# A change to a kernel

A Trainium2 kernel in Tile. Each change is traced through the code before it is run; then its result is given, and at the end why.

## The reference

~~~python
import numpy as np
import jax
import jax.numpy as jnp
def _softmax(x, axis=-1):
    return jax.nn.softmax(x, axis=axis)
def _gelu(x):
    return jax.nn.gelu(x, approximate=True)
def _silu(x):
    return jax.nn.silu(x)
def _sigmoid(x):
    return jax.nn.sigmoid(x)
def _layernorm(x, axis=-1, eps=1e-5):
    m = jnp.mean(x, axis=axis, keepdims=True)
    v = jnp.var(x, axis=axis, keepdims=True)
    return (x - m) / jnp.sqrt(v + eps)
def _scatter_add(tgt, idx, src, axis=0):
    return tgt.at[idx].add(src)
def _segment_sum(src, seg, n):
    return jax.ops.segment_sum(src, seg, n)
kernel_name = 'mk_gnn_resnorm_d1_gnn_768_125b85'
def setup_inputs(seed: int = 0):
    np.random.seed(seed)
    _w = jnp.asarray
    def _rec_inputs():
        import jax
        import jax.numpy as jnp
        _gk = jax.random.key(seed)
        x = -0.000364 + 1 * jax.random.normal(jax.random.fold_in(_gk, 1), (10000, 768), jnp.float32)
        _s = jax.random.randint(jax.random.fold_in(_gk, 2), (80000,), 0, 10000, jnp.int32)
        _d = jax.random.randint(jax.random.fold_in(_gk, 3), (80000,), 0, 10000, jnp.int32)
        _loop = jnp.arange(10000, dtype=jnp.int32)
        src = jnp.concatenate([_s, _d, _loop])
        dst = jnp.concatenate([_d, _s, _loop])
        _o = jnp.argsort(dst, stable=True)
        src = src[_o]
        dst = dst[_o]
        return x, src, dst
    x, src, dst = _rec_inputs()
    def _L0_gnn_setup():
        import jax, jax.numpy as jnp
        import numpy as np
        N_NODES = 20000
        N_EDGES = 160000
        IN_DIM = 768
        HID = 256
        HEADS = 4
        OUT_DIM = 768
        LN_EPS = 1e-05
        def _add_self_loops(edge_index, n):
            loop = jnp.arange(n, dtype=edge_index.dtype)
            return jnp.concatenate([edge_index, jnp.stack([loop, loop])], axis=1)
        def gat_conv(x, edge_index, W, a_src, a_dst, bias, heads, out_ch, concat):
            n = x.shape[0]
            ei = _add_self_loops(edge_index, n)
            src, dst = (ei[0], ei[1])
            xl = (x @ W).reshape(n, heads, out_ch)
            alpha_src = jnp.einsum('nhc,hc->nh', xl, a_src)
            alpha_dst = jnp.einsum('nhc,hc->nh', xl, a_dst)
            e = jax.nn.leaky_relu(alpha_src[src] + alpha_dst[dst], 0.2)
            m = jax.ops.segment_max(e, dst, num_segments=n)
            e = jnp.exp(e - m[dst])
            s = jax.ops.segment_sum(e, dst, num_segments=n)
            alpha = e / (s[dst] + 1e-16)
            msg = xl[src] * alpha[:, :, None]
            out = jax.ops.segment_sum(msg, dst, num_segments=n)
            out = out.reshape(n, heads * out_ch) if concat else out.mean(axis=1)
            return out + bias
        def layer_norm(x, g, b):
            mu = jnp.mean(x, axis=-1, keepdims=True)
            var = jnp.var(x, axis=-1, keepdims=True)
            return (x - mu) * jax.lax.rsqrt(var + LN_EPS) * g + b
        key = jax.random.key(seed)
        ks = jax.random.split(key, 16)
        s = 0.02
        HC = HID * HEADS
        return {'x': jax.random.normal(ks[0], (N_NODES, IN_DIM), jnp.float32), 'edge_index': jax.random.randint(ks[1], (2, N_EDGES), 0, N_NODES, jnp.int64 if jax.config.jax_enable_x64 else jnp.int32), 'W1': jax.random.normal(ks[2], (IN_DIM, HC), jnp.float32) * s, 'a_src1': jax.random.normal(ks[3], (HEADS, HID), jnp.float32) * s, 'a_dst1': jax.random.normal(ks[4], (HEADS, HID), jnp.float32) * s, 'b1': jnp.zeros((HC,), jnp.float32), 'g1': jnp.ones((HC,), jnp.float32), 'be1': jnp.zeros((HC,), jnp.float32), 'Wr1': jax.random.normal(ks[5], (IN_DIM, HC), jnp.float32) * s, 'br1': jnp.zeros((HC,), jnp.float32), 'W2': jax.random.normal(ks[6], (HC, OUT_DIM), jnp.float32) * s, 'a_src2': jax.random.normal(ks[7], (1, OUT_DIM), jnp.float32) * s, 'a_dst2': jax.random.normal(ks[8], (1, OUT_DIM), jnp.float32) * s, 'b2': jnp.zeros((OUT_DIM,), jnp.float32), 'g2': jnp.ones((OUT_DIM,), jnp.float32), 'be2': jnp.zeros((OUT_DIM,), jnp.float32), 'Wr2': jax.random.normal(ks[9], (HC, OUT_DIM), jnp.float32) * s, 'br2': jnp.zeros((OUT_DIM,), jnp.float32)}
    _L0_gnn_all = _L0_gnn_setup()
    _L0_gnn_in = {k: v for k, v in _L0_gnn_all.items() if k in ('W1', 'a_src1', 'a_dst1', 'b1', 'g1', 'be1', 'Wr1', 'br1', 'W2', 'a_src2', 'a_dst2', 'b2', 'g2', 'be2', 'Wr2', 'br2', )}
    del _L0_gnn_all
    return {
        "x": x,
        "src": src,
        "dst": dst,
        "L0_gnn_W1": _L0_gnn_in["W1"],
        "L0_gnn_a_src1": _L0_gnn_in["a_src1"],
        "L0_gnn_a_dst1": _L0_gnn_in["a_dst1"],
        "L0_gnn_b1": _L0_gnn_in["b1"],
        "L0_gnn_g1": _L0_gnn_in["g1"],
        "L0_gnn_be1": _L0_gnn_in["be1"],
        "L0_gnn_Wr1": _L0_gnn_in["Wr1"],
        "L0_gnn_br1": _L0_gnn_in["br1"],
        "L0_gnn_W2": _L0_gnn_in["W2"],
        "L0_gnn_a_src2": _L0_gnn_in["a_src2"],
        "L0_gnn_a_dst2": _L0_gnn_in["a_dst2"],
        "L0_gnn_b2": _L0_gnn_in["b2"],
        "L0_gnn_g2": _L0_gnn_in["g2"],
        "L0_gnn_be2": _L0_gnn_in["be2"],
        "L0_gnn_Wr2": _L0_gnn_in["Wr2"],
        "L0_gnn_br2": _L0_gnn_in["br2"],
    }
def reference(x, src, dst, L0_gnn_W1, L0_gnn_a_src1, L0_gnn_a_dst1, L0_gnn_b1, L0_gnn_g1, L0_gnn_be1, L0_gnn_Wr1, L0_gnn_br1, L0_gnn_W2, L0_gnn_a_src2, L0_gnn_a_dst2, L0_gnn_b2, L0_gnn_g2, L0_gnn_be2, L0_gnn_Wr2, L0_gnn_br2):
    import jax
    import jax.numpy as jnp
    def _L0_gnn_ref(x, edge_index, W1, a_src1, a_dst1, b1, g1, be1, Wr1, br1, W2, a_src2, a_dst2, b2, g2, be2, Wr2, br2):
        import jax, jax.numpy as jnp
        import numpy as np
        N_NODES = 20000
        N_EDGES = 160000
        IN_DIM = 768
        HID = 256
        HEADS = 4
        OUT_DIM = 768
        LN_EPS = 1e-05
        def _add_self_loops(edge_index, n):
            loop = jnp.arange(n, dtype=edge_index.dtype)
            return jnp.concatenate([edge_index, jnp.stack([loop, loop])], axis=1)
        def gat_conv(x, edge_index, W, a_src, a_dst, bias, heads, out_ch, concat):
            n = x.shape[0]
            ei = _add_self_loops(edge_index, n)
            src, dst = (ei[0], ei[1])
            xl = (x @ W).reshape(n, heads, out_ch)
            alpha_src = jnp.einsum('nhc,hc->nh', xl, a_src)
            alpha_dst = jnp.einsum('nhc,hc->nh', xl, a_dst)
            e = jax.nn.leaky_relu(alpha_src[src] + alpha_dst[dst], 0.2)
            m = jax.ops.segment_max(e, dst, num_segments=n)
            e = jnp.exp(e - m[dst])
            s = jax.ops.segment_sum(e, dst, num_segments=n)
            alpha = e / (s[dst] + 1e-16)
            msg = xl[src] * alpha[:, :, None]
            out = jax.ops.segment_sum(msg, dst, num_segments=n)
            out = out.reshape(n, heads * out_ch) if concat else out.mean(axis=1)
            return out + bias
        def layer_norm(x, g, b):
            mu = jnp.mean(x, axis=-1, keepdims=True)
            var = jnp.var(x, axis=-1, keepdims=True)
            return (x - mu) * jax.lax.rsqrt(var + LN_EPS) * g + b
        h0 = x
        h = gat_conv(x, edge_index, W1, a_src1, a_dst1, b1, HEADS, HID, True)
        h = layer_norm(h, g1, be1)
        h = jax.nn.relu(h)
        h = h + (h0 @ Wr1 + br1)
        h1 = h
        h = gat_conv(h, edge_index, W2, a_src2, a_dst2, b2, 1, OUT_DIM, False)
        h = layer_norm(h, g2, be2)
        h = h + (h1 @ Wr2 + br2)
        return h
    edge_index = jnp.stack([src, dst])
    x = _layernorm(x + _L0_gnn_ref(x, edge_index, L0_gnn_W1, L0_gnn_a_src1, L0_gnn_a_dst1, L0_gnn_b1, L0_gnn_g1, L0_gnn_be1, L0_gnn_Wr1, L0_gnn_br1, L0_gnn_W2, L0_gnn_a_src2, L0_gnn_a_dst2, L0_gnn_b2, L0_gnn_g2, L0_gnn_be2, L0_gnn_Wr2, L0_gnn_br2), axis=-1)
    return x
~~~

## The kernel

This version passes the check below. Parts that the changes do not touch are left out, as marked.

~~~python
import itertools
import math
from contextlib import ExitStack, contextmanager
import concourse.bass as bass
import concourse.tile as tile
from concourse import mybir
from concourse._compat import with_exitstack
from concourse.bass import ds
from concourse.masks import make_identity
F32 = mybir.dt.float32
I32 = mybir.dt.int32
BF16 = mybir.dt.bfloat16
AF = mybir.ActivationFunctionType
OP = mybir.AluOpType
AX = mybir.AxisListType
P = 128
BANK = 512
# ... lines 18 to 25 left out
G = 4
RING1 = 29
RING2 = 41
LEAD = 3
QUAD = 32
# ... lines 31 to 50 left out
def gnn_kernel(ctx, tc, x, x_cols, src, dst, src_col, dst_col, W1, a_src1, a_dst1, b1, g1, be1, Wr1, br1,
# ... lines 52 to 56 left out
    C1, C2 = H1 * DH1, H2 * DH2
    R1, R2 = C1 + 2 * H1 + 1, C2 + 2 * H2
    NT = -(-N // P)
    NP = NT * P
    NCH = src_col.shape[1]
    NA = dst.shape[0] // (P * P)
    CAPS = slot_counts(N, n_edges)
    SLOTS = CAPS
    TURNS = list(range(NT - 1, -1, -2))
    TURNS += sorted(set(range(NT)) - set(TURNS))
    FIRST, TOTAL = [0] * NT, 0
    for t in TURNS:
        FIRST[t], TOTAL = TOTAL, TOTAL + SLOTS[t]
    WAVES = [(n - 1) // G for n in SLOTS]
    SINGLE = sum(n - G * w for n, w in zip(SLOTS, WAVES))
    COLUMN, ALONE, WAVE = [0] * TOTAL, [0] * NT, [0] * NT
    a = w = 0
    for t in TURNS:
        ALONE[t], WAVE[t], u = a, w, SLOTS[t] - G * WAVES[t]
# ... lines 76 to 78 left out
    PSUM = bass.MemoryType.PSUM
    K0, K1 = D0 // P, C1 // P
# ... lines 81 to 88 left out
    consts = ctx.enter_context(tc.tile_pool(name="consts", bufs=1))
    ps_big = ps_tr = None
    @contextmanager
    def psum_for_products():
        nonlocal ps_big, ps_tr
        with tc.tile_pool(name="ps_big", bufs=2, space=PSUM) as ps_big, \
                tc.tile_pool(name="ps_tr", bufs=2, space=PSUM) as ps_tr:
            yield
    ident = consts.tile([P, P], F32, name="ident")
# ... lines 98 to 103 left out
    slots = consts.tile([P, TOTAL], I32, name="slots")
    order = consts.tile([P, NT], I32, name="order")
    loops = consts.tile([P, NT], F32, name="loops")
    fits = consts.tile([1, 1], I32, name="fits")
    lift = consts.tile([P, 1], F32, name="lift")
# ... lines 109 to 131 left out
        p = (pool or ps_big).tile([P, 2 * BANK], F32, name="big")
# ... lines 133 to 158 left out
    def prepare():
        with tc.tile_pool(name="prep", bufs=1, side="right") as pool, \
                tc.tile_pool(name="prep2", bufs=2, side="right") as pool2:
# ... lines 162 to 175 left out
            last = pool.tile([P, NA], F32, name="last")
# ... lines 177 to 183 left out
            NB = NT + 1
# ... lines 185 to 189 left out
            at = pool.tile([P, NB], I32, name="at")
# ... lines 191 to 232 left out
            before = pool.tile([P, NT + 1, D], BF16, name="before")
# ... lines 234 to 376 left out
    def divided(small, h_, acc, total, bias, heads, dh):
        inv = small.tile([P, heads], F32, name="inv")
# ... lines 379 to 387 left out
    class Ring:
        def __init__(self, pool, table, row, size, own, index, more=0):
            self.table, self.size, self.own, self.issued, self.index = table, size, own, 0, index
            self.row = row
            self.rows = pool.tile([P, size, row + more], F32, name="ring")
        def fetch(self, upto):
            for q in range(self.issued, min(upto, TOTAL)):
                if q in self.own:
                    nc.sync.dma_start(self.slot(q)[:, :self.row],
                                      self.table[self.own[q] * P:(self.own[q] + 1) * P, :])
                elif q < self.size or self.own:
                    gather(self.slot(q)[:, :self.row], self.table[:, :], self.index(q))
                else:
                    gather(self.slot(q)[:, :self.row], self.table[:, :], self.index(q), bounds_check=NP - 1,
                           oob_is_err=False)
                self.issued = q + 1
        def slot(self, q):
            return self.rows[:, q % self.size, :]
        def parts(self, lo, hi):
# ... lines 407 to 411 left out
    def logits(small, ring, lo, hi, ad, heads, c, top=None):
# ... lines 413 to 437 left out
    def doubled(e, t):
        nc.vector.tensor_scalar(e[:, 0], e[:, 0], loops[:, TURNS[t]:TURNS[t] + 1], None, op0=OP.mult)
    def multiply(row, e, dh):
        for h in range(e.shape[1]):
            s = slice(h * dh, (h + 1) * dh)
            nc.scalar.activation(row[:, s], row[:, s], AF.Copy, scale=e[:, h:h + 1])
    def weigh(acc, row, e, dh, shared=False):
        if shared:
            c = e.shape[1] * dh
            nc.vector.tensor_add(acc[:, :c], acc[:, :c], row[:, :c])
            return
        for h in range(e.shape[1]):
            s = slice(h * dh, (h + 1) * dh)
            nc.vector.scalar_tensor_tensor(acc[:, s], row[:, s], e[:, h:h + 1], acc[:, s],
                                           op0=OP.mult, op1=OP.add)
    def attend_parts(small, ring, acc, h_, ad, bias, heads, dh, t, summed):
        c = heads * dh
        groups = -(-SLOTS[t] * 2 // ring.size)
        cuts = [FIRST[t] + SLOTS[t] * g // groups for g in range(groups + 1)]
        top = total = None
        nc.vector.memset(acc[:, :c], 0.0)
        for lo, hi in zip(cuts, cuts[1:]):
            e, new = logits(small, ring, lo, hi, ad, heads, c, top)
            if lo == FIRST[t]:
                doubled(e, t)
            part = small.tile([P, heads], F32, name="part")
            nc.vector.reduce_sum(part, e.rearrange("p k h -> p h k"), axis=AX.X)
            if top is not None:
                fade = small.tile([P, heads], F32, name="fade")
                nc.vector.tensor_sub(fade, top, new)
                nc.scalar.activation(fade, fade, AF.Exp)
                for h in range(heads):
                    s = slice(h * dh, (h + 1) * dh)
                    nc.vector.tensor_scalar(acc[:, s], acc[:, s], fade[:, h:h + 1], None, op0=OP.mult)
                nc.vector.tensor_mul(fade, total, fade)
                nc.vector.tensor_add(part, part, fade)
            top, total = new, part
            sums, m = summed(lo, e)
            for q in range(lo + m, hi):
                shared = q >= lo + m + (hi - lo - m) // 3
                if shared:
                    multiply(ring.slot(q), e[:, q - lo], dh)
                weigh(acc, ring.slot(q), e[:, q - lo], dh, shared=shared)
            nc.vector.tensor_add(acc[:, :c], acc[:, :c], sums[:, :c])
            ring.fetch(hi + ring.size)
# ... lines 483 to 485 left out
    def deviation(small, parts):
        st = small.tile([P, len(parts), 6], F32, name="st")
        for j, a in enumerate(parts):
# ... lines 489 to 494 left out
    def scaled(to, parts, mean_and_deviation, g, b):
        mean, inv = mean_and_deviation
        c = 0
        for a in parts:
            d = c + a.shape[1]
            nc.vector.scalar_tensor_tensor(to[:, c:d], a, mean, g[:, c:d], op0=OP.subtract, op1=OP.mult)
            c = d
        nc.vector.reciprocal(inv, inv)
        nc.vector.scalar_tensor_tensor(to, to, inv, b, op0=OP.mult, op1=OP.add)
    def load(s, w):
        nc.sync.dma_start(s[:, :, :w.shape[1]], w.rearrange("(k p) n -> p k n", p=P))
    def spread_br1(pool, name):
        to = pool.tile([P, K1, P], F32, name=name)
        nc.vector.tensor_copy(to, br1_c[:, :, None].to_broadcast([P, K1, P]))
        return to
    wp = ctx.enter_context(tc.tile_pool(name="wp", bufs=1, side="right"))
    w2, wr1 = (wp.tile([P, k, n], F32, name=s) for s, k, n in (("w2", K1, R2), ("wr1", K0, C1)))
    with tc.tile_pool(name="w1", bufs=1) as w1p, tc.tile_pool(name="l1", bufs=2) as io, \
# ... lines 513 to 515 left out
        def load_x(t):
            if t < NT:
                xTs[t] = io.tile([P, K0, P], F32, name="xT", bufs=3)
# ... lines 519 to 528 left out
        nc.scalar.dma_start(table2[NP:NP + 1, :], none[:, C1 - C2:C1 + 2 * H2])
        b1_b = w1p.tile([P, R1], F32, name="none")[:, :C1]
        nc.scalar.dma_start(b1_b, bass.AP(tensor=b1.tensor, offset=b1.offset, ap=[[0, P], [1, C1]]))
        def weight_steps():
            with nc.allow_non_contiguous_dma(reason="1024 numbers"):
                nc.scalar.dma_start(br1_c, br1.rearrange("(k p) -> p k", p=P))
            yield
            yield
            brT = spread_br1(w1p, "brT")
            load(w2, W2)
            for i, a in enumerate((a_dst2, a_src2)):
                vec = spread(w1p, a, "a2")
                for k in range(K1):
                    yield
                    m = io.tile([P, C1], F32, name="scr")[:, :C2]
                    nc.vector.tensor_mul(m, w2[:, k, :C2], vec)
                    nc.scalar.activation(m, m, AF.Copy, accum_out=w2[:, k, C2 + i:C2 + i + 1])
            load(wr1, Wr1)
            yield
            q = product(brT, w2, R2)
            row = io.tile([P, R1], F32, name="row")
            nc.scalar.copy(row[:, :R2], q[:, :R2])
            nc.vector.tensor_add(lift, row[:, C2:C2 + 1], row[:, C2 + 1:R2])
            nc.scalar.dma_start(shift, row[0:1, :C2])
        steps = itertools.zip_longest(prepare(), weight_steps())
        for t in range(NT):
            p = product(xTs.pop(t), w1, C1)
            row = io.tile([P, R1], F32, name="row")
            nc.scalar.copy(row[:, :C1], p[:, :C1])
            for i, vec in enumerate((ad_b, as_b)):
                m = io.tile([P, C1], F32, name="scr")
                nc.vector.tensor_mul(m, p[:, :C1], vec)
                for h in range(H1):
                    s = slice(h * DH1, (h + 1) * DH1)
                    nc.scalar.activation(m[:, s], m[:, s], AF.Copy,
                                         accum_out=row[:, C1 + i * H1 + h:C1 + i * H1 + h + 1])
            nc.gpsimd.tensor_add(row[:, :C1], row[:, :C1], b1_b)
            load_x(t + 2)
            nc.sync.dma_start(table1[t * P:(t + 1) * P, :R1 - 1], row[:, :R1 - 1])
            next(steps, None)
        for _ in steps:
            pass
    SLOTS, FIRST, WAVES, ALONE, WAVE = ([v[t] for t in TURNS] for v in (SLOTS, FIRST, WAVES, ALONE, WAVE))
    def nodes(t):
        return order[:, TURNS[t]:TURNS[t] + 1]
    def ordered_layer1():
        with tc.tile_pool(name="b1", bufs=1) as pool, tc.tile_pool(name="small1", bufs=2) as small, \
                tc.tile_pool(name="ps_acc1", bufs=2, space=PSUM) as ps_acc, \
                tc.tile_pool(name="ps_h1", bufs=2, space=PSUM) as ps_half, \
                tc.tile_pool(name="ps_r1", bufs=1, space=PSUM) as ps_r, tc.manual_schedule():
            ring = Ring(pool, table1, R1, RING1, {}, lambda q: slots[:, COLUMN[q]:COLUMN[q] + 1])
            def fetch_x(t):
                xt = pool.tile([P, D0], F32, name="xt")
                gather(xt, x[:, :], nodes(t))
                return xt
            def halves(to, a):
                moves, per = [], BANK // P
                for j in range(0, to.shape[1], per):
                    m = min(per, to.shape[1] - j)
                    p = ps_half.tile([P, BANK], F32, name="half").rearrange("p (k n) -> p k n", n=P)
                    for i in range(m):
                        nc.tensor.transpose(p[:, i, :], a[:, (j + i) * P:(j + i + 1) * P], ident)
                    moves.append(lambda j=j, m=m, p=p: nc.scalar.copy(to[:, j:j + m, :], p[:, :m, :]))
                return moves
            def from_x(t):
                xT = pool.tile([P, K0, P], F32, name="xT")
                moves = halves(xT, xt)
                nc.sync.dma_start(x_d[t], xt)
                return xT, moves
            xt = fetch_x(0)
            ring.fetch(RING1)
            g1_b, be1_b = (spread(pool, v, n) for v, n in ((g1, "g1"), (be1, "be1")))
            def on_pe(t):
                return min(max(SLOTS[t] // 2 - 5, 1), ON_PE1, SLOTS[t])
            def summed(acc, diagonals, e, q, lo, hi, m):
                for k in range(lo, hi):
                    for i in range(H1):
                        nc.scalar.activation(diagonals[:, k * H1 + i, :], ident, AF.Copy,
                                             scale=e[:, k, i:i + 1])
                for k in range(lo, hi):
                    for i in range(H1):
                        c, d = i * DH1, (i + 1) * DH1
                        nc.tensor.matmul(acc[:, c:d], diagonals[:, k * H1 + i, :], ring.slot(q + k)[:, c:d],
                                         start=(k == 0 and c % BANK == 0),
                                         stop=(k == m - 1 and (d % BANK == 0 or d == C1)),
                                         skip_group_check=True)
            def weights_of(t):
                n, m = SLOTS[t], on_pe(t)
                e, _ = logits(small, ring, FIRST[t], FIRST[t] + n, ring.slot(FIRST[t])[:, C1:C1 + H1], H1, C1)
                yield e
                normalised(small, e, H1, t)
                acc = ps_acc.tile([P, 2 * BANK], F32, name="acc")
                diagonals = pool.tile([P, ON_PE1 * H1, P], F32, name="diagonals")
                for lo, hi in ((0, min(m, 2)), (min(m, 2), m)):
                    summed(acc, diagonals, e, FIRST[t], lo, hi, m)
                    yield acc
            def shared(t, k):
                return (k - on_pe(t)) % SHARE > 0
            last = None
            full = None
            ready = []
            ahead = iter(())
            def store(t):
                nonlocal full
                row = pool.tile([P, R2], F32, name="row")
                for c, q in full:
                    nc.scalar.copy(row[:, c:c + q.shape[1]], q)
                full = None
                nc.sync.dma_start(table2[TURNS[t] * P:(TURNS[t] + 1) * P, :], row)
# ... lines 638 to 641 left out
            for t in range(NT + 1):
                live, events = t < NT, []
                n = SLOTS[t] if live else 0
                first = done = on_pe(t) if live else 0
                whole = live and n <= ring.size
# ... lines 647 to 649 left out
                def multiplied(upto):
                    nonlocal done
                    while whole and done < min(upto, n):
                        if shared(t, done):
                            multiply(ring.slot(FIRST[t] + done), e[:, done], DH1)
# ... lines 655 to 657 left out
                if last:
                    r_before, means = last
                    stats = deviation(small, pieces(means[:, :C1], BANK))
                for _ in ahead:
                    pass
                if full is not None:
# ... lines 664 to 668 left out
                if last:
                    h = pool.tile([P, C1], F32, name="h")
                    scaled(h, [means[:, :C1]], stats, g1_b, be1_b)
                    nc.vector.scalar_tensor_tensor(h, h, 0.0, r_before[:, :C1], op0=OP.max, op1=OP.add)
# ... lines 673 to 675 left out
                if last:
                    hT = pool.tile([P, K1, P], F32, name="hT")
                    events = [(first + j, move) for j, move in enumerate(halves(hT, h))]
                if live and t:
                    r = product(xT, wr1, C1, ps_r)
                def to_layer2():
                    nonlocal full
                    nc.sync.dma_start(h1_d[t - 1], hT.rearrange("p k n -> p (k n)"))
                    full = []
                    for c in range(0, R2, BANK):
                        q = ps_half.tile([P, BANK], F32, name="half")[:, :min(BANK, R2 - c)]
                        for j in range(K1):
                            nc.tensor.matmul(q, hT[:, j, :], w2[:, j, c:c + q.shape[1]],
                                             start=(j == 0), stop=(j == K1 - 1))
                        full.append((c, q))
                if last:
                    events.append((first + 2, to_layer2))
                def next_x():
                    nonlocal xt
                    xt = fetch_x(t + 1)
                if t + 1 < NT:
                    events.append((first + 2, next_x))
                def due(k):
                    while events and events[0][0] <= k:
                        events.pop(0)[1]()
                if live and not whole:
                    due(n)
                    sums, acc = (ps_acc.tile([P, 2 * BANK], F32, name="acc") for _ in range(2))
                    ad = small.tile([P, H1], F32, name="ad")
                    nc.vector.tensor_copy(ad, ring.slot(FIRST[t])[:, C1:C1 + H1])
                    def some(q, e):
                        m = min(ON_PE1, e.shape[1])
                        diagonals = pool.tile([P, ON_PE1 * H1, P], F32, name="diagonals")
                        summed(sums, diagonals, e, q, 0, m, m)
                        return sums, m
                    h = pool.tile([P, C1], F32, name="h")
                    attend_parts(small, ring, h, acc, ad, None, H1, DH1, t, some)
                ready = []
                ahead = iter(())
                if whole and t + 1 < NT and SLOTS[t + 1] + LEAD <= ring.size:
                    ahead = weights_of(t + 1)
                for k in range(n if whole else 0):
                    multiplied(k + 1 + LEAD)
                    if n - LEAD <= k < n - LEAD + 2:
                        ready += itertools.islice(ahead, 1)
                    if k >= first:
                        weigh(acc, ring.slot(FIRST[t] + k), e[:, k], DH1, shared=shared(t, k))
                    ring.fetch(FIRST[t] + k + 1 + ring.size)
                    due(k)
                due(DEGREES)
                ready += itertools.islice(ahead, max(2 - len(ready), 0))
                last = None
                if live:
                    last = r, acc
            store(NT - 1)
    def ordered_layer2():
        nonlocal ps_big
        with tc.tile_pool(name="b2", bufs=1) as pool, tc.tile_pool(name="small2", bufs=2) as small, \
                tc.tile_pool(name="ps_acc2", bufs=2, space=PSUM) as ps_acc, \
                tc.tile_pool(name="ps_q2", bufs=2, space=PSUM) as ps_big, tc.manual_schedule():
            wr2 = wr1.rearrange("p k n -> p (k n)")[:, :K1 * C2].rearrange("p (k n) -> p k n", n=C2)
            load(wr2, Wr2)
            parts = pieces(w2.rearrange("p k n -> p (k n)")[:, :6 * C1], C1)
            QUADS = [slice(g * QUAD, (g + 1) * QUAD) for g in range(G)]
            wide = pool.tile([P, (TOTAL - SINGLE) // G, G], I32, name="wide")
            narrow = slots[:, SINGLE:].rearrange("p (j s) -> p j s", s=G)
            for s, to in enumerate(QUADS):
                for g, come in enumerate(QUADS):
# ... lines 744 to 754 stand in the diff
            rest, flat = full, ring.rows.rearrange("p k n -> p (k n)")
            def at_end(n):
                nonlocal rest
                rest -= n
                return flat[:, rest:rest + n]
            brT = at_end(C1).rearrange("p (k n) -> p k n", n=P)
            nc.vector.tensor_copy(brT, br1_c[:, :, None].to_broadcast([P, K1, P]))
            firsts = [(at_end(C1), at_end(D0)) for _ in range(min(2, NT))][::-1]
            whole = rest // (R2 + 1)
            assert SLOTS[0] <= whole and NT > 1
            nc.vector.memset(ring.rows[:, :whole, R2], 1.0)
            def fetch_x(t):
                hT, xt = firsts[t] if t < 2 else (parts[t % 2], parts[2 + t % 2][:, :D0])
                nc.sync.dma_start(hT, h1_d[t])
                nc.sync.dma_start(xt, x_d[t])
                return hT.rearrange("p (k n) -> p k n", n=P), xt
            ins = {0: fetch_x(0)}
            ring.fetch(whole)
            adds = [parts[4][:, :C2], parts[5][:, :C2]]
            for to, v in zip(adds, (shift, br2)):
                nc.sync.dma_start(to, bass.AP(tensor=v.tensor, offset=v.offset, ap=[[0, P], [1, C2]]))
            b2_b = spread(pool, b2, "b2", nc.sync)
            ins[1] = fetch_x(1)
            g2_b, be2_b = (spread(pool, v, n, nc.sync) for v, n in ((g2, "g2"), (be2, "be2")))
            nc.vector.tensor_add(b2_b, b2_b, adds[0])
            nc.vector.tensor_add(be2_b, be2_b, adds[1])
            number = pool.tile([P, 1], F32, name="number")
            nc.gpsimd.iota(number, pattern=[[0, 1]], base=0, channel_multiplier=1,
                           allow_small_or_imprecise_dtypes=True)
            quad = pool.tile([P, G], F32, name="quad")
            mask = pool.tile([P, QUAD], F32, name="mask")
            for g, s in enumerate(QUADS):
                nc.vector.tensor_scalar(mask[s], node[s, s], number[s], None, op0=OP.is_equal)
            nc.vector.memset(quad, 0.0)
            for g, s in enumerate(QUADS):
# ... lines 790 to 806 stand in the diff
                    z = QUADS[0]
                    nc.vector.reduce_max(top[z, 0], f[z, :, :G].rearrange("p s g -> p g s"), axis=AX.X)
                    nc.vector.tensor_max(top[z, 0], top[z, 0], f[z, :, G])
                    nc.vector.tensor_add(top[z, 0], top[z, 0], f[z, :, G + 1])
                    nc.vector.tensor_copy(top[z, 1], f[z, :, G + 1])
                    leaky(top[z, 0], top[z, 0])
                    for s in QUADS[1:]:
# ... lines 814 to 876 stand in the diff
                nc.vector.tensor_add(h, h, r[:, :C2])
                mean, inv = deviation(small, pieces(h, C2 // 2))
                yield
                nc.vector.reciprocal(inv, inv)
                less = small.tile([P, 1], F32, name="less")
                nc.vector.scalar_tensor_tensor(less, mean, -1.0, inv, op0=OP.mult, op1=OP.mult)
                nc.scalar.activation(h, h, AF.Identity, bias=less, scale=inv)
                nc.gpsimd.indirect_dma_start(
# ... lines 885 to 910 stand in the diff
        def scaled_norm(small, a, n, g, b):
            mean, inv = inverse_deviation(small, a, n)
            nc.vector.scalar_tensor_tensor(a, a, mean, g, op0=OP.subtract, op1=OP.mult)
            nc.vector.scalar_tensor_tensor(a, a, inv, b, op0=OP.mult, op1=OP.add)
        def plain_norm(small, a, n):
            mean, inv = inverse_deviation(small, a, n)
            nc.vector.tensor_scalar(a, a, mean, inv, op0=OP.subtract, op1=OP.mult)
        def after_layer1(work, small, acc, total, xt, wr1, w2, wr2, vec):
            b1_b, g1_b, be1_b, br1_b = vec
            h = work.tile([P, C1], F32, name="h")
            r = product(transposed(work, xt, D0, "xT"), wr1, C1)
            rb = work.tile([P, C1], F32, name="rb")
            nc.vector.tensor_add(rb, r[:, :C1], br1_b)
            divided(small, h, acc, total, b1_b, H1, DH1)
            scaled_norm(small, h, C1, g1_b, be1_b)
            nc.vector.scalar_tensor_tensor(h, h, 0.0, rb, op0=OP.max, op1=OP.add)
            hT = transposed(work, h, C1, "hT")
            q = product(hT, w2, R2)
            row = work.tile([P, R2], F32, name="row")
            nc.scalar.copy(row, q[:, :R2])
            q = product(hT, wr2, C2)
            nc.vector.tensor_add(xt, q[:, :C2], xt)
            return row, xt
        def after_layer2(keep, small, acc, total, r2, vec):
            b2_b, g2_b, be2_b = vec
            h = keep.tile([P, C2], F32, name="h")
            divided(small, h, acc, total, b2_b, H2, DH2)
            scaled_norm(small, h, C2, g2_b, be2_b)
            nc.vector.tensor_add(h, h, r2)
            plain_norm(small, h, C2)
            return h
        def layer2_vectors(pool):
            b2_b, g2_b, be2_b, br2_b = (spread(pool, v, n) for v, n in
                                        ((b2, "b2"), (g2, "g2"), (be2, "be2"), (br2, "br2")))
            nc.vector.tensor_add(be2_b, be2_b, br2_b)
            return b2_b, g2_b, be2_b
        def rows_of(t):
            return min(P, N - t * P)
        def find_bounds(bounds):
            with tc.tile_pool(name="find", bufs=1) as pool:
                rows = pool.tile([P, NA, P], I32, name="rows")
                nc.sync.dma_start(rows, bass.AP(tensor=dst.tensor, offset=0,
                                                ap=[[P, P], [P * P, NA], [1, P]]))
                ends = pool.tile([P, 2, NA], F32, name="ends")
                nc.vector.tensor_reduce(ends[:, 0], rows, axis=AX.X, op=OP.min)
                nc.vector.tensor_reduce(ends[:, 1], rows, axis=AX.X, op=OP.max)
                least, most = (pool.tile([P, NA, P], F32, name=n) for n in ("least", "most"))
                for i, to in enumerate((least, most)):
                    for a in range(NA):
                        p = ps_tr.tile([P, BANK // P, P], F32, name="tr")
                        nc.tensor.transpose(p[:, 0, :], ends[:, i, a:a + 1].to_broadcast([P, P]), ident)
                        nc.vector.tensor_copy(to[:, a, :], p[:, 0, :])
                span = pool.tile([P, 2], F32, name="span")
                for i in range(2):
                    nc.gpsimd.iota(span[:, i:i + 1], pattern=[[0, 1]], base=i * (P - 1),
# ... lines 966 to 969 left out
                nc.vector.scalar_tensor_tensor(hit, least.rearrange("p a e -> p (a e)"), span[:, 1:2], hit,
                                               op0=OP.is_le, op1=OP.mult)
                at = pool.tile([P, NA * P], F32, name="at")
                got = pool.tile([P, 2], F32, name="got")
                for i, (step, base) in enumerate(((-1, NA * P), (1, 1))):
                    nc.gpsimd.iota(at, pattern=[[step, NA * P]], base=base, channel_multiplier=0,
                                   allow_small_or_imprecise_dtypes=True)
                    nc.vector.tensor_mul(at, at, hit)
                    nc.vector.reduce_max(got[:, i:i + 1], at, axis=AX.X)
                nc.vector.tensor_scalar(got[:, 0:1], got[:, 0:1], -1.0, float(NA * P), op0=OP.mult, op1=OP.add)
                nc.vector.tensor_tensor(got[:, 0:1], got[:, 0:1], got[:, 1:2], op=OP.min)
                nc.vector.tensor_copy(bounds, got)
        def attend_chunks(keep, work, small, lists, table, row, heads, dh, t):
            srcs, dsts, bounds = lists
            c = heads * dh
            zg = BANK // P // heads
            acc = keep.tile([P, row], F32, name="gacc")
            nc.sync.dma_start(acc, table[t * P:(t + 1) * P, :])
            top = keep.tile([P, heads], F32, name="top")
            nc.vector.tensor_copy(top, acc[:, c + heads:c + 2 * heads])
# ... lines 990 to 994 left out
            nc.vector.tensor_add(tmp, top, adm[:, :heads])
# ... lines 996 to 1000 left out
            with tc.For_i(lo, hi, G) as i:
                idx = small.tile([P, G], I32, name="idx")
                nc.vector.tensor_copy(idx, srcs[:, ds(i, G)])
                own = small.tile([P, G], F32, name="own")
                nc.vector.tensor_scalar(own, dsts[:, ds(i, G)], float(-t * P), None, op0=OP.add)
                xg = work.tile([P, G, row], F32, name="gx")
# ... lines 1007 to 1009 left out
                nc.vector.tensor_tensor(hot, node[:, None, :].to_broadcast([P, G, P]),
                                        own[:, :, None].to_broadcast([P, G, P]), op=OP.is_equal)
                off = work.tile([P, G, P], F32, name="off")
                nc.gpsimd.tensor_scalar(off, hot, BIG, -BIG, op0=OP.mult, op1=OP.add)
                hotT = work.tile([P, G, P], F32, name="hotT")
                ph = ps_tr.tile([P, BANK // P, P], F32, name="tr")
                for g in range(G):
                    nc.tensor.transpose(ph[:, g, :], hot[:, g, :], ident)
                nc.scalar.copy(hotT, ph)
                tops = small.tile([P, G, heads], F32, name="tops")
                for g in range(0, G, zg):
                    z = work.tile([P, zg, heads, P], F32, name="z")
                    nc.vector.tensor_tensor(
                        z, off[:, g:g + zg, None, :].to_broadcast([P, zg, heads, P]),
                        xg[:, g:g + zg, c + heads:c + 2 * heads, None].to_broadcast([P, zg, heads, P]), op=OP.add)
                    pz = ps_tr.tile([P, BANK // P, P], F32, name="tr")
                    for j in range(zg):
                        for h in range(heads):
                            nc.tensor.transpose(pz[:, j * heads + h, :], z[:, j, h, :], ident)
                    nc.vector.reduce_max(tops[:, g:g + zg, :].rearrange("p g h -> p (g h)"), pz, axis=AX.X)
                best = small.tile([P, heads], F32, name="best")
                nc.vector.reduce_max(best, tops.rearrange("p g h -> p h g"), axis=AX.X)
                nc.vector.tensor_max(top, top, best)
                tmp = small.tile([P, heads], F32, name="tmp")
                nc.vector.tensor_add(tmp, top, adm[:, :heads])
# ... lines 1035 to 1040 left out
                sel = ps_tr.tile([P, BANK // P, P], F32, name="tr").rearrange("p a b -> p (a b)")
# ... lines 1042 to 1050 left out
                tot = ps_tr.tile([P, BANK // P, P], F32, name="tr")[:, 0, :heads]
                agg = ps_big.tile([P, 2 * BANK], F32, name="big")
                for g in range(G):
                    nc.tensor.matmul(tot, hot[:, g, :], e[:, g, :], start=(g == 0), stop=(g == G - 1))
                for g in range(G):
# ... lines 1056 to 1058 left out
                    for h in range(heads):
                        for k in range(h * dh, (h + 1) * dh, BANK):
                            ke = min((h + 1) * dh, k + BANK)
                            nc.tensor.matmul(agg[:, k:ke], wt[:, h, :], xg[:, g, k:ke],
                                             start=(g == 0 and k % BANK == 0),
                                             stop=(g == G - 1 and (ke % BANK == 0 or ke == c)),
                                             skip_group_check=True)
                for h in range(heads):
                    s = slice(h * dh, (h + 1) * dh)
                    nc.vector.scalar_tensor_tensor(acc[:, s], acc[:, s], fade[:, h:h + 1], agg[:, s],
                                                   op0=OP.mult, op1=OP.add)
# ... lines 1070 to 1072 left out
        with ExitStack() as s:
            s.enter_context(psum_for_products())
            lp = s.enter_context(tc.tile_pool(name="lists", bufs=1))
# ... lines 1076 to 1080 left out
            wr2 = weights(lp, Wr2, "wr2")
# ... lines 1082 to 1084 left out
            with tc.tile_pool(name="gkeep", bufs=1) as keep, tc.tile_pool(name="gwork", bufs=1) as work, \
                    tc.tile_pool(name="gsmall", bufs=1) as small:
                for t in range(NT):
                    xt = keep.tile([P, D0], F32, name="xt")
                    r = rows_of(t)
                    if r < P:
                        nc.vector.memset(xt, 0.0)
                    nc.sync.dma_start(xt[:r], x[t * P:t * P + r, :])
                    acc, total = attend_chunks(keep, work, small, lists, table1, R1, H1, DH1, t)
                    row, r2 = after_layer1(work, small, acc, total, xt, wr1, w2, wr2, vec1)
                    nc.sync.dma_start(table2[t * P:(t + 1) * P, :], row)
                    nc.sync.dma_start(res2[t * P:(t + 1) * P, :], r2)
            with tc.tile_pool(name="gv2", bufs=1) as vp, tc.tile_pool(name="gkeep2", bufs=1) as keep, \
                    tc.tile_pool(name="gwork2", bufs=1) as work, tc.tile_pool(name="gsmall2", bufs=1) as small:
                vec2 = layer2_vectors(vp)
                for t in range(NT):
                    r2 = keep.tile([P, C2], F32, name="r2")
                    nc.sync.dma_start(r2, res2[t * P:(t + 1) * P, :])
                    acc, total = attend_chunks(keep, work, small, lists, table2, R2, H2, DH2, t)
# ... lines 1104 to 1151 left out
~~~

## The check

Each version is built for the chip and then run in the instruction-level simulator with its race detector on. The run must end, and the outputs must be finite and agree with the reference within bounds. A version can fail by a data race, a semaphore race, a deadlock, NaN or inf, wrong values, a read of memory that it has not written, or a refusal by the build. The simulator fills memory that was never written with NaN and refuses most reads of bytes that still belong to an earlier tile. Tile gives a tile its slot at its first write; tiles of one tag take their slots in the order in which the code first writes them, while other ready work may be reordered; a deadlock over slots is found when the kernel is built.

## Change 1, to the kernel above

~~~diff
--- before.py
+++ after.py
@@ -744,11 +744,12 @@
                     nc.vector.tensor_copy(wide[to, :, g], narrow[come, :, s])
             own, at = {}, {}
             for t in range(NT):
-                own[FIRST[t] + G * WAVES[t]] = TURNS[t]
+                own[FIRST[t]] = TURNS[t]
+                u = SLOTS[t] - G * WAVES[t]
                 for k in range(SLOTS[t]):
-                    j, g = WAVE[t] + k // G, k % G
-                    c = ALONE[t] + k - G * WAVES[t]
-                    at[FIRST[t] + k] = (wide[:, j, g:g + 1] if k < G * WAVES[t] else slots[:, c:c + 1])
+                    j, g = WAVE[t] + (k - u) // G, (k - u) % G
+                    c = ALONE[t] + k
+                    at[FIRST[t] + k] = slots[:, c:c + 1] if k < u else wide[:, j, g:g + 1]
             ring = Ring(pool, table2, R2, RING2, own, at.get, more=1)
             assert max(SLOTS) <= RING2 and G * QUAD == P
             full = RING2 * (R2 + 1)
@@ -790,17 +791,19 @@
                 nc.vector.memset(quad[s, g:g + 1], 1.0)
             def exponents(t):
                 n, w = SLOTS[t], WAVES[t]
-                m = G * w
+                u = n - G * w
                 e = small.tile([P, RING2], F32, name="e")[:, :n]
                 for a, b, rows in ring.parts(FIRST[t], FIRST[t] + n):
                     nc.vector.tensor_copy(e[:, a - FIRST[t]:b - FIRST[t]], rows[:, :, C2 + 1])
                 F = G + 2
                 f = small.tile([P, G, F], F32, name="f")
-                nc.vector.tensor_add(f[:, 0, G + 1:], ring.slot(FIRST[t] + m)[:, C2:C2 + 1], lift)
-                nc.vector.reduce_max(f[:, 0, G:G + 1], e[:, m:], axis=AX.X)
-                top = small.tile([P, 2, G], F32, name="top")
+                ad = f[:, 0, G + 1:]
+                nc.vector.tensor_add(ad, ring.slot(FIRST[t])[:, C2:C2 + 1], lift)
+                nc.vector.reduce_max(f[:, 0, G:G + 1], e[:, :u], axis=AX.X)
+                peak = small.tile([P, 1], F32, name="peak")
                 if w:
-                    waves = e[:, :m].rearrange("p (j g) -> p j g", g=G)
+                    top = small.tile([P, 2, G], F32, name="top")
+                    waves = e[:, u:].rearrange("p (j g) -> p j g", g=G)
                     nc.vector.reduce_max(f[:, 0, :G], waves.rearrange("p j g -> p g j"), axis=AX.X)
                     for g in range(1, G):
                         nc.vector.tensor_copy(f[QUADS[0], g, :], f[QUADS[g], 0, :])
@@ -814,63 +817,65 @@
                         nc.vector.tensor_copy(top[s], top[z])
                     mine = small.tile([P, G], F32, name="mine")
                     nc.vector.tensor_mul(mine, top[:, 0], quad)
-                    peak = small.tile([P, 1], F32, name="peak")
                     nc.vector.reduce_sum(peak, mine, axis=AX.X)
                     nc.vector.tensor_tensor(waves, waves, top[:, None, 1, :].to_broadcast([P, w, G]), op=OP.add)
                 else:
-                    peak = small.tile([P, 1], F32, name="peak")
-                    nc.vector.tensor_add(peak, f[:, 0, G:G + 1], f[:, 0, G + 1:])
+                    nc.vector.tensor_add(peak, f[:, 0, G:G + 1], ad)
                     leaky(peak, peak)
-                nc.vector.tensor_scalar(e[:, m:], e[:, m:], f[:, 0, G + 1:], None, op0=OP.add)
+                nc.vector.tensor_scalar(e[:, :u], e[:, :u], ad, None, op0=OP.add)
                 leaky(e, e)
                 if w:
                     nc.vector.tensor_tensor(waves, waves, top[:, None, 0, :].to_broadcast([P, w, G]),
                                             op=OP.subtract)
-                nc.vector.tensor_scalar(e[:, m:], e[:, m:], peak, None, op0=OP.subtract)
+                nc.vector.tensor_scalar(e[:, :u], e[:, :u], peak, None, op0=OP.subtract)
                 nc.scalar.activation(e, e, AF.Exp)
                 return e
-            def summed(t, e):
-                m = G * WAVES[t]
-                nc.vector.tensor_scalar(e[:, m:m + 1], e[:, m:m + 1], loops[:, TURNS[t]:TURNS[t] + 1], None,
-                                        op0=OP.mult)
-                acc = ps_acc.tile([P, 2 * BANK], F32, name="acc")
-                if not m:
-                    return acc
-                spots = pool.tile([P, G * (RING2 // G), QUAD], F32, name="spots", bufs=2)[:, :m]
-                nc.vector.tensor_tensor(spots, mask[:, None, :].to_broadcast([P, m, QUAD]),
-                                        e[:, :m, None].to_broadcast([P, m, QUAD]), op=OP.mult)
-                for k in range(0, m, G):
+            def weighed(t, e):
+                n, w = SLOTS[t], WAVES[t]
+                u = n - G * w
+                spots = None
+                if w:
+                    spots = pool.tile([P, G * (RING2 // G), QUAD], F32, name="spots", bufs=2)[:, :n - u]
+                    nc.vector.tensor_tensor(spots, mask[:, None, :].to_broadcast([P, n - u, QUAD]),
+                                            e[:, u:, None].to_broadcast([P, n - u, QUAD]), op=OP.mult)
+                nc.vector.tensor_scalar(e[:, :1], e[:, :1], loops[:, TURNS[t]:TURNS[t] + 1], None, op0=OP.mult)
+                h = parts[4 + t % 2][:, :R2 + 1]
+                for k in range(u):
+                    row = ring.slot(FIRST[t] + k)
+                    if k:
+                        nc.vector.scalar_tensor_tensor(h, row, e[:, k:k + 1], h, op0=OP.mult, op1=OP.add)
+                    else:
+                        nc.vector.tensor_scalar(h, row, e[:, :1], None, op0=OP.mult)
+                return spots
+            def summed(t, spots, acc):
+                w = WAVES[t]
+                q = FIRST[t] + SLOTS[t] - G * w
+                for j in range(w):
                     for c in range(0, R2 + 1, BANK):
                         d = min(R2 + 1, c + BANK)
                         for g, s in enumerate(QUADS):
-                            nc.tensor.matmul(acc[s, c:d], spots[:, k + g, :],
-                                             ring.slot(FIRST[t] + k + g)[:, c:d],
-                                             start=(k == 0), stop=(k == m - G), skip_group_check=True)
-                return acc
-            def singles(t, e, acc):
-                c, m = R2 + 1, G * WAVES[t]
-                for k in range(m, SLOTS[t]):
-                    row = ring.slot(FIRST[t] + k)[:, :c]
-                    if k:
-                        nc.vector.scalar_tensor_tensor(acc[:, :c], row, e[:, k:k + 1], acc[:, :c],
-                                                       op0=OP.mult, op1=OP.add)
-                    else:
-                        nc.vector.tensor_scalar(acc[:, :c], row, e[:, :1], None, op0=OP.mult)
-            def residual(t):
+                            nc.tensor.matmul(acc[s, c:d], spots[:, G * j + g, :], ring.slot(q + G * j + g)[:, c:d],
+                                             start=(j == 0), stop=(j == w - 1), skip_group_check=True)
+                    yield
+            def residual(t, r):
                 hT, xt = ins.pop(t)
-                r = ps_big.tile([P, 2 * BANK], F32, name="big")
                 for c in range(0, C2, BANK):
                     d = min(C2, c + BANK)
-                    nc.tensor.matmul(r[:, c:d], ident, xt[:, c:d], start=True, stop=False)
+                    nc.tensor.matmul(r[:, c:d], ident, xt[:, c:d], start=True, stop=False, skip_group_check=True)
                     for j in range(K1):
-                        nc.tensor.matmul(r[:, c:d], hT[:, j, :], wr2[:, j, c:d], start=False, stop=(j == K1 - 1))
-                return r
+                        nc.tensor.matmul(r[:, c:d], hT[:, j, :], wr2[:, j, c:d], start=False, stop=(j == K1 - 1),
+                                         skip_group_check=True)
+                        if j % 2:
+                            yield
             def norms(t, acc, r):
-                h = parts[4 + t % 2][:, :C2]
+                whole_h = parts[4 + t % 2]
+                h = whole_h[:, :C2]
+                if acc is not None:
+                    nc.vector.tensor_add(whole_h[:, :R2 + 1], whole_h[:, :R2 + 1], acc[:, :R2 + 1])
                 inv = small.tile([P, 1], F32, name="inv")
-                nc.vector.tensor_scalar(inv, acc[:, R2:R2 + 1], 1e-16, None, op0=OP.add)
+                nc.vector.tensor_scalar(inv, whole_h[:, R2:R2 + 1], 1e-16, None, op0=OP.add)
                 nc.vector.reciprocal(inv, inv)
-                nc.vector.scalar_tensor_tensor(h, acc[:, :C2], inv, b2_b, op0=OP.mult, op1=OP.add)
+                nc.vector.scalar_tensor_tensor(h, h, inv, b2_b, op0=OP.mult, op1=OP.add)
                 stats = deviation(small, pieces(h, C2 // 2))
                 yield
                 scaled(h, [h], stats, g2_b, be2_b)
@@ -885,26 +890,41 @@
                     out=out, out_offset=bass.IndirectOffsetOnAxis(ap=nodes(t), axis=0),
                     in_=h, in_offset=None, bounds_check=N - 1, oob_is_err=False)
                 yield
+            def residual_of(t):
+                r = ps_big.tile([P, 2 * BANK], F32, name="big")
+                return r, residual(t, r)
             q = product(brT, wr2, C2)
-            rs = {0: residual(0)}
+            r, steps = residual_of(0)
+            for _ in steps:
+                pass
             last = iter(())
             for t in range(NT):
                 e = exponents(t)
                 next(last, None)
-                acc = summed(t, e)
+                spots = weighed(t, e)
+                ring.fetch(FIRST[t] + SLOTS[t] - G * WAVES[t] + RING2)
                 next(last, None)
                 if not t:
                     nc.vector.tensor_add(be2_b, be2_b, q[:, :C2])
+                acc = ps_acc.tile([P, 2 * BANK], F32, name="acc") if WAVES[t] else None
+                sums = summed(t, spots, acc) if WAVES[t] else iter(())
+                steps = iter(())
                 if t + 1 < NT:
-                    rs[t + 1] = residual(t + 1)
+                    r_next, steps = residual_of(t + 1)
+                next(sums, None)
+                for _ in sums:
+                    next(steps, None)
+                    next(steps, None)
+                for _ in steps:
+                    pass
                 if not t:
                     nc.vector.memset(ring.rows[:, whole:, R2], 1.0)
-                singles(t, e, acc)
                 next(last, None)
                 ring.fetch(FIRST[t] + SLOTS[t] + RING2)
                 if t + 2 < NT:
                     ins[t + 2] = fetch_x(t + 2)
-                last = norms(t, acc, rs.pop(t))
+                last = norms(t, acc, r)
+                r = r_next
             for _ in last:
                 pass
     def general_path():
~~~

### Trace

1. The hunks in order.
- Hunk 1: `own` and `at` put the `u = SLOTS[t] - G * WAVES[t]` single slots first and the waves after; touches `slots`, `wide`, ring order.
- Hunk 2: `exponents` swaps `e[:, m:]` and `e[:, :m]` for `e[:, :u]` and `e[:, u:]`; `peak` is allocated earlier, `top` only under `if w`.
- Hunk 3: new `weighed` writes `spots` and sums the singles into SBUF `parts[4 + t % 2][:, :R2 + 1]`; `summed` and `residual` become generators over `acc` (`ps_acc`) and `r` (`ps_big`); `norms` adds `acc` into `whole_h`.
- Hunk 4: main loop gains an early `ring.fetch`, interleaves `sums` with `steps`, passes `r` and `r_next`.

2. Numbers. C1 = 1024, C2 = 768, H2 = 1, R2 = 770, ring row 771, NT = 79, K1 = 8. `full = 41 * 771 = 31611`. `at_end` takes 1024 + 2 * (1024 + 768) = 4608, so `rest` = 27003 and `whole` = 35 (35 * 771 = 26985). Slots 35 to 40 overlap `brT` and `firsts`. `parts` cuts 6144 columns of `w2` (8 * 770 = 6160) into six of 1024, so 771 columns fit. `slot_counts` is left out, so SLOTS values below are examples.

3. Indices. For n = 20: w = 19 // 4 = 4, u = 4. Old singles were k = 16..19 with `c = ALONE + 0..3`; new k = 0..3 gives the same columns. Old waves k = 0..15 used `j = WAVE + k // 4`; new k = 4..19 uses `(k - 4) // 4`, the same range. Since w = (n - 1) // 4, u lies in 1..4, so `e[:, :u]` is never empty. The own row moves to `FIRST[t]`, matching `ring.slot(FIRST[t])[:, C2:C2 + 1]` and the `loops` factor on `e[:, :1]`. `summed` starts at `q = FIRST + u` and pairs `spots[:, G * j + g]` with `e[:, u + G * j + g]`. The maps agree.

4. Trip 0 and the ring's tail. Does the new `ring.fetch(FIRST[t] + u + RING2)` overwrite live data? Before it, `ring.fetch(whole)` issued q = 0..34. At t = 0 it issues q = 35..40 + u. Slots 35..40 begin at flat 26985, so the gathers write over `brT` and both `firsts` pairs; q = 41..40 + u reuse slots 0..u-1, already read by `weighed(0)`.
- `brT` was read by `q = product(brT, wr2, C2)` and `firsts[0]` by the drained `residual_of(0)`, both before the loop.
- `firsts[1]` is different. After `[::-1]`, `firsts[1]` is the pair taken first: `hT` at 29563..30587, `xt` at 28795..29563. It was loaded by `ins[1] = fetch_x(1)` and is read by `residual(1, r)`.
- Slot 37 spans 28527..29298, slot 38 29298..30069, slot 39 30069..30840. These cover all of 28795..30587.
- In the old loop `rs[t + 1] = residual(t + 1)` stood before the only `ring.fetch`. In the new loop the early fetch stands before `residual_of(t + 1)`, so in program order the gathers of q = 37, 38, 39 write these bytes and then `matmul(r[:, c:d], ident, xt[:, c:d], ...)` and `hT[:, j, :]` read them.
- All are views of the one tile `ring.rows`, and Tile orders accesses by program order: the gathers wait for the `fetch_x(1)` loads, the matmuls wait for the gathers. No race and no foreign-tile read; `residual(1)` multiplies `table2` rows in place of `x_d[1]` and `h1_d[1]`.
- The residual for t = 1 is therefore wrong for the 128 nodes of that tile.

5. Finite or not? The gathered bytes are 770 columns of `table2` rows, written by `store(t)` in layer 1 with the full `row` of R2 columns. Column 770 of slots 37 and 38 keeps the loaded `xt` or `hT` value. One row is special: `table2[NP:NP + 1, :]` comes from `none[:, C1 - C2:C1 + 2 * H2]`, whose fill is left out; it is the padding row and its last column is the source logit, which must be very negative for `Exp` to remove it. Do slots 37..39 fetch it? `assert SLOTS[0] <= whole` puts q = 37..39 in turn 1 or later, and whether they hold padding depends on left-out lines. If a large finite value entered `xt` through `ident`, `deviation` would square it, and overflow is possible. The printed lines do not give the value; what they show is garbage of ordinary size from real rows, which the final norm turns into finite wrong output.

6. The ones column. `memset(ring.rows[:, whole:, R2], 1.0)` still follows the drained `steps` at t = 0 and precedes `weighed(1)` and `summed(1)`. The gathers write `[:, :self.row]`, 770 columns, so column 770 is separate. Slots 0..34 got theirs before. Each `row` of 771 columns is fully written when read.

7. `adds` against `weighed(0)`. `adds[0]` is `parts[4][:, :C2]`, read by `tensor_add(b2_b, b2_b, adds[0])` before the loop; `weighed(0)` overwrites it later on the same engine under Tile's dependency. `adds[1]` in `parts[5]` is likewise consumed before `weighed(1)`. The k = 0 branch writes all 771 columns before `norms` reads column R2.

8. Lifetime of `parts[4 + t % 2]`. `norms(t)` has three yields: after the first `deviation`, after the second, after the scatter. Trip t + 1 calls `next(last, None)` three times, so the scatter of tile t is issued in trip t + 1. `weighed(t + 2)` rewrites that part one trip later and waits on the scatter's read. `weighed(t + 1)` uses the other part while `norms(t)` is open.

9. PSUM tags. `big`, two slots: `q`, then r(0). At t = 0 `tensor_add(be2_b, be2_b, q[:, :C2])` precedes the first write of r(1), which frees the slot of `q`. At trip t, r(t - 1) is last read by `tensor_add(h, h, r[:, :C2])` in the second `next(last)`, ahead of r(t + 1). `acc`: acc(t - 1) is read in the first `next(last)` of trip t. No slot cycle. Interleaved groups sit in different tiles, hence different banks; each `start=(j == 0)` hits its own bank and quadrant, which the Trainium skill, "PSUM — Partial Sum Buffer", states are independent. Columns 0:512 and 512:771 each lie in one bank. The new `tensor_add` has one PSUM input.

10. Middle and last trips. At trip t the early fetch reaches q < FIRST + u + 41, replacing slots of q < FIRST + u, all read by `exponents` and `weighed`. The waves' slots are replaced only by the late fetch, after `sums` is drained. At t = 78 `min(upto, TOTAL)` caps the fetch, `r = r_next` rebinds the old name harmlessly, and the trailing loop finishes `norms`.

11. Weighing. One fault is certain on every schedule: the early fetch at t = 0 overwrites `firsts[1]` before `residual(1)` reads it, in an ordered way the race detector has no cause to flag. Overflow through the padding row is possible but rests on left-out lines. The forecast is a completed run whose tile t = 1 differs from the reference.

Verdict before the run: it gives wrong values (chance of passing: 4 in 100).

### Result

The version produced NaN or inf.

~~~text
NonfiniteError: st_24121 has 68 nonfinite elements, 4.427083333333334%
~~~

## Trying a fix

Step 4 found it: q = 37 to 39 overwrite `firsts[1]` before `residual(1)`. The message's 68 nonfinite elements, 4.427 percent of 1536 = 128 * 2 * 6, fit an `st` of `deviation`. Overflow from step 5's padding logits is likely. Trip 0 must skip the early fetch.

~~~diff
--- before.py
+++ after.py
@@ -903,5 +903,6 @@
                 next(last, None)
                 spots = weighed(t, e)
-                ring.fetch(FIRST[t] + SLOTS[t] - G * WAVES[t] + RING2)
+                if t:
+                    ring.fetch(FIRST[t] + SLOTS[t] - G * WAVES[t] + RING2)
                 next(last, None)
                 if not t:
~~~

In trip 0 only the late `ring.fetch` runs, after `steps` is drained, so `residual(1)` reads the loaded `firsts[1]`. With that fetch every row trip 1 needs is issued, and later trips keep the early fetch, when `ins` uses `parts` instead of the ring. No tile or PSUM slot is added. The remaining risk is a second source of nonfinite values in left-out lines; the index maps and `acc` groups recount cleanly. Chance of passing: 88 in 100.

The patched version passed the check.

The pass confirms that trip 0's early fetch was the fault; the patched version was not run on a chip. The patch cures it and gives up the early fetch in trip 0, an overlap. "Trip 0 must skip the early fetch" is too strong: placing that fetch after `steps` is drained would also do. The padding overflow was a guess at left-out lines, marked likely, and no run tested it alone.

## Why change 1 failed

The rule comes from the code: ring slots from `whole` up are free only after the last read of what `at_end` parked there. Tile orders accesses to `ring.rows` but does not restore program order that a change has turned round. Before the change, `rs[t + 1] = residual(t + 1)` stood ahead of the loop's only fetch and protected the pair. A chip would overwrite the same bytes and give a bad tile 1.

The trace in hindsight. Step 4 found the overwrite and its numbers recount correctly. Step 5 leaned to the wrong outcome: "what they show is garbage of ordinary size from real rows". It left open whether slots 37 to 39 hold padding, then forecast as if they held real rows on all 128 partitions. The printed code points the other way: `CAPS = slot_counts(N, n_edges)` gives one slot count per tile for 128 nodes, likely of varying degree, and `table2[NP:NP + 1, :]` exists as a filler row, so some partitions likely fetch it in a gathered slot, though not in a tile's own slot, which is a plain load.

The step noted that the logit "must be very negative" but never placed column 769 of slots 37 and 38: 29296 and 30067, that is `xt` column 501 and `hT` column 504. `ident` passes the first into `r`, ahead of the second `deviation`. Step 11 then called overflow merely possible. The fill value is left out, so this path to nonfinite values stays likely, not shown. The patched version passed with that one fetch held back, so no second fault showed; steps 3 and 4 decide the case and hold.

To carry over. When a ring fetch moves earlier, list everything parked in the ring's tail on the first trip and find its last read. If live data is overwritten, check whether a padding sentinel column falls inside it before a variance, since that can decide between wrong values and inf.
